# Prefetch depth of the activation groups in the sync engine's load schedule

A Trainium2 kernel in raw Bass, reviewed for correctness before it was run.

## The reference

~~~python
import numpy as np
import jax
import jax.numpy as jnp
def _softmax(x, axis=-1):
    return jax.nn.softmax(x, axis=axis)
def _gelu(x):
    return jax.nn.gelu(x, approximate=True)
def _silu(x):
    return jax.nn.silu(x)
def _sigmoid(x):
    return jax.nn.sigmoid(x)
def _layernorm(x, axis=-1, eps=1e-05):
    m = jnp.mean(x, axis=axis, keepdims=True)
    v = jnp.var(x, axis=axis, keepdims=True)
    return (x - m) / jnp.sqrt(v + eps)
def _scatter_add(tgt, idx, src, axis=0):
    return tgt.at[idx].add(src)
def _segment_sum(src, seg, n):
    return jax.ops.segment_sum(src, seg, n)
kernel_name = 'mk_cond_resid_d2_seqx_r2_60581c'
def setup_inputs(seed: int=0):
    np.random.seed(seed)
    _w = jnp.asarray
    def _rec_inputs():
        import jax
        import jax.numpy as jnp
        _rk = jax.random.key(seed)
        x = -7.109e-05 + 0.9999 * jax.random.normal(jax.random.fold_in(_rk, 1), (8, 512, 2048), jnp.float32)
        _lenS = 512 - jax.random.randint(jax.random.fold_in(_rk, 7), (8,), 0, max(1, 512 // 4) + 1, jnp.int32)
        _lenS2 = 512 - jax.random.randint(jax.random.fold_in(_rk, 8), (8,), 0, max(1, 512 // 4) + 1, jnp.int32)
        itok_B_4_50 = jax.random.randint(jax.random.fold_in(_rk, 11), (8,), 4, 51, jnp.int32)
        itok_B_0_23 = jax.random.randint(jax.random.fold_in(_rk, 12), (8,), 0, 24, jnp.int32)
        return (x, itok_B_4_50, itok_B_0_23)
    x, itok_B_4_50, itok_B_0_23 = _rec_inputs()
    def _L0_cond_setup():
        import jax, jax.numpy as jnp
        import numpy as np
        RANK = 16
        ALPHA = 16.0
        SCALING = ALPHA / RANK
        key = jax.random.key(seed)
        k1, k2, k3, k4 = jax.random.split(key, 4)
        batch, n_tok, d_in, d_out, n_adapters, rank = (8, 1024, 2048, 2048, 64, RANK)
        x = jax.random.normal(k1, (batch, n_tok, d_in), dtype=jnp.float32)
        A = jax.random.normal(k2, (n_adapters, d_out, rank), dtype=jnp.float32) * 0.02
        B = jax.random.normal(k3, (n_adapters, rank, d_in), dtype=jnp.float32)
        adapter_ids = jax.random.randint(k4, (batch,), 0, n_adapters, dtype=jnp.int32)
        return {'x': x, 'A': A, 'B': B, 'adapter_ids': adapter_ids}
    _L0_cond_all = _L0_cond_setup()
    _L0_cond_in = {k: v for k, v in _L0_cond_all.items() if k in ('A', 'B')}
    del _L0_cond_all
    def _L1_cond_setup():
        import jax, jax.numpy as jnp
        import numpy as np
        R = 16
        ALPHA = 32
        SCALING = ALPHA / R
        SLOTS = 32
        IN_F = 2048
        OUT_F = 2048
        B, T = (8, 512)
        key = jax.random.key(seed)
        k1, k2, k3, k4, k5, k6 = jax.random.split(key, 6)
        x = jax.random.normal(k1, (B, T, IN_F), dtype=jnp.float32)
        adapter_mapping = jax.random.randint(k2, (B,), 0, SLOTS, dtype=jnp.int32)
        W = jax.random.normal(k3, (OUT_F, IN_F), dtype=jnp.float32) * 0.02
        b = jax.random.normal(k4, (OUT_F,), dtype=jnp.float32) * 0.02
        lora_As = jax.random.normal(k5, (SLOTS, IN_F, R), dtype=jnp.float32) * 0.02
        lora_Bs = jax.random.normal(k6, (SLOTS, R, OUT_F), dtype=jnp.float32) * 0.02
        return {'x': x, 'adapter_mapping': adapter_mapping, 'W': W, 'b': b, 'lora_As': lora_As, 'lora_Bs': lora_Bs}
    _L1_cond_all = _L1_cond_setup()
    _L1_cond_in = {k: v for k, v in _L1_cond_all.items() if k in ('W', 'b', 'lora_As', 'lora_Bs')}
    del _L1_cond_all
    return {'x': x, 'itok_B_4_50': itok_B_4_50, 'itok_B_0_23': itok_B_0_23, 'L0_cond_A': _L0_cond_in['A'], 'L0_cond_B': _L0_cond_in['B'], 'L1_cond_W': _L1_cond_in['W'], 'L1_cond_b': _L1_cond_in['b'], 'L1_cond_lora_As': _L1_cond_in['lora_As'], 'L1_cond_lora_Bs': _L1_cond_in['lora_Bs']}
def reference(x, itok_B_4_50, itok_B_0_23, L0_cond_A, L0_cond_B, L1_cond_W, L1_cond_b, L1_cond_lora_As, L1_cond_lora_Bs):
    import jax
    import jax.numpy as jnp
    def _L0_cond_ref(x, A, B, adapter_ids):
        import jax, jax.numpy as jnp
        import numpy as np
        RANK = 16
        ALPHA = 16.0
        SCALING = ALPHA / RANK
        B_req = B[adapter_ids]
        A_req = A[adapter_ids]
        Bx = jnp.einsum('bni,bri->bnr', x, B_req)
        out = jnp.einsum('bnr,bor->bno', Bx, A_req)
        return out * SCALING
    def _L1_cond_ref(x, adapter_mapping, W, b, lora_As, lora_Bs):
        import jax, jax.numpy as jnp
        import numpy as np
        R = 16
        ALPHA = 32
        SCALING = ALPHA / R
        SLOTS = 32
        IN_F = 2048
        OUT_F = 2048
        B, T = (8, 512)
        base_out = jnp.einsum('bti,oi->bto', x, W) + b
        A = lora_As[adapter_mapping]
        Bm = lora_Bs[adapter_mapping]
        lora_h = jnp.einsum('bti,bir->btr', x, A)
        lora_out = jnp.einsum('btr,bro->bto', lora_h, Bm)
        return base_out + lora_out * SCALING
    x = x + _L0_cond_ref(x, L0_cond_A, L0_cond_B, itok_B_4_50)
    x = x + _L1_cond_ref(x, itok_B_0_23, L1_cond_W, L1_cond_b, L1_cond_lora_As, L1_cond_lora_Bs)
    return x
_drawn_inputs = setup_inputs
def setup_inputs(seed=0):
    import zlib
    import numpy as np
    out = dict(_drawn_inputs(seed))
    spreads = {}
    factors = {'L1_cond_b': 8.0}
    for name, (base, spread) in spreads.items():
        noise = np.random.default_rng([zlib.crc32(name.encode()), seed]).standard_normal(out[name].shape)
        drawn = base * np.exp(spread * noise) if base else spread * noise
        out[name] = jnp.asarray(drawn.astype(out[name].dtype))
    for name, factor in factors.items():
        out[name] = (out[name] * factor).astype(out[name].dtype)
    return out
~~~

## The kernel before

This version passed the check below.

~~~python
from contextlib import ExitStack
import concourse.bass as bass
from concourse import mybir
F32 = mybir.dt.float32
F32R = mybir.dt.float32r
I32 = mybir.dt.int32
ALU = mybir.AluOpType
ACT = mybir.ActivationFunctionType
P = 128
NB = 8
T = 512
D = 2048
C = D // P
R = 16
REP = P // R
Q = 4
QC = C // Q
SCALE1 = 32.0 / R
XG = 2
XSLOTS = 4
DMA = 16
X_PAIRS = 2
Y_PAIR = 3
PAIRS = C // 2
WINDOWS = C // 2
GROUPS = [slice(32 * g, 32 * (g + 1)) for g in range(4)]
HALVES = [slice(0, P // 2), slice(P // 2, P)]
def build(nc, x, ids0, ids1, a0, a0_down, b0, w, bias, a1, b1, eye, copies_of, out):
    with ExitStack() as ctx:
        def sb(name, shape, dt):
            return ctx.enter_context(nc.sbuf_tensor(name, shape, dt))
        def bank(name):
            return ctx.enter_context(nc.psum_tensor(name, [P, T], F32))
        def sem(name):
            return ctx.enter_context(nc.semaphore(name))
        act_hi = [sb(f"act_hi{i}", [P, C, T], F32R) for i in range(2)]
        act_lo = [sb(f"act_lo{i}", [P, C, T], F32R) for i in range(2)]
        x_stage = sb("x_stage", [P, XSLOTS, XG, T], F32)
        y_sum = sb("y_sum", [P, 2, T], F32)
        w_raw = [sb(f"w_raw{i}", [P, C + 1, P], F32) for i in range(2)]
        w_hi = sb("w_hi", [P, C + 1, P], F32R)
        w_lo = sb("w_lo", [P, C, P], F32R)
        b0_raw = sb("b0_raw", [P, C, R], F32)
        a1_raw = sb("a1_raw", [P, C, R], F32)
        a0_raw = sb("a0_raw", [P, C, R], F32)
        down = sb("down", [P, C, 4, 2, R], F32R)
        cross = sb("cross", [P, 4, 2, R], F32R)
        cross_small = sb("cross_small", [R, R], F32)
        copier = sb("copier", [R, P], F32)
        up0_raw = sb("up0_raw", [P, D], F32)
        up0 = sb("up0", [P, 2, 2, P], F32R)
        identity_raw = y_sum[:, 0, 0:P]
        identity = sb("identity", [P, P], F32R)
        rank0 = sb("rank0", [P, T], F32R)
        rank1 = [sb(f"rank1_{i}", [P, T], F32R) for i in range(2)]
        out_stage = [sb(f"out_stage{i}", [P, T], F32) for i in range(2)]
        bias_sb = sb("bias_sb", [P, C], F32)
        ids_sb = sb("ids_sb", [1, 2, NB], I32)
        acc = [bank(f"acc{i}") for i in range(2)]
        up_ps = [bank(f"up_ps{i}") for i in range(4)]
        down_ps = bank("down_ps")
        cross_ps = bank("cross_ps")
        ids_loaded = sem("ids_loaded")
        bias_loaded = sem("bias_loaded")
        identity_loaded = sem("identity_loaded")
        w_loaded = [sem(f"w_loaded{i}") for i in range(2)]
        x_loaded = [sem(f"x_loaded{i}") for i in range(XSLOTS)]
        x_rest_loaded = [sem(f"x_rest_loaded{i}") for i in range(XSLOTS)]
        b0_loaded = sem("b0_loaded")
        a1_loaded = sem("a1_loaded")
        a0_loaded = sem("a0_loaded")
        up0_loaded = sem("up0_loaded")
        w_hi_ready = sem("w_hi_ready")
        w_ready = sem("w_ready")
        quarter_done = sem("quarter_done")
        out_part = sem("out_part")
        out_ready = sem("out_ready")
        out_stored = [sem(f"out_stored{i}") for i in range(2)]
        x_hi_ready = sem("x_hi_ready")
        x_ready = sem("x_ready")
        down_hi_ready = sem("down_hi_ready")
        down_ready = sem("down_ready")
        down_done = sem("down_done")
        cross_done = sem("cross_done")
        cross_read = sem("cross_read")
        copies_done = sem("copies_done")
        copier_loaded = sem("copier_loaded")
        cross_hi_ready = sem("cross_hi_ready")
        cross_ready = sem("cross_ready")
        cross_zeroed = sem("cross_zeroed")
        rank1_done = sem("rank1_done")
        rank0_hi_ready = sem("rank0_hi_ready")
        rank0_ready = sem("rank0_ready")
        rank1_hi_ready = sem("rank1_hi_ready")
        rank1_ready = sem("rank1_ready")
        up0_hi_ready = sem("up0_hi_ready")
        up0_ready = sem("up0_ready")
        up0_done = sem("up0_done")
        y_part = sem("y_part")
        y_sum_ready = sem("y_sum_ready")
        y_hi_ready = sem("y_hi_ready")
        y_ready = sem("y_ready")
        block = ctx.enter_context(nc.Block())
        def first_x_stage(g):
            if g < XSLOTS:
                return x_stage[:, g], x_loaded[g]
            g -= XSLOTS
            half = w_raw[g // 2][:, 0:C, :].rearrange("p (g i k) f -> p g i (k f)", g=2, i=XG)
            return half[:, g % 2], x_rest_loaded[g]
        def f32(ap):
            return ap.bitcast(F32)
        def batches(eng, batch):
            with eng.Fori(0, NB // 2 - 1) as i:
                batch(2 * i, 0, True)
                batch(2 * i + 1, 1, True)
            batch(NB - 2, 0, True)
            batch(NB - 1, 1, False)
        @block.sync
        def _(sp):
            def load_w(n, o, s, k, first=False):
                if not first:
                    sp.wait_ge(w_ready, Q * (2 * k + s - 1))
                sp.dma_start(w_raw[s][:, 0:C, :],
                             w[bass.ds(o, 1)].rearrange("u p c f -> (u p) c f")).then_inc(w_loaded[s], DMA)
                a = sp.value_load(ids_sb[0:1, 1, bass.ds(n, 1)], min_val=0, max_val=b1.shape[0] - 1)
                sp.dma_start(
                    w_raw[s][:, C, :],
                    b1[bass.ds(a, 1), bass.ds(o, 1)].rearrange("u v r f -> (u v) r f")
                    .broadcast_to([REP, R, P])).then_inc(w_loaded[s], DMA)
            def load_x(m, g, first=False):
                if not first:
                    sp.wait_ge(x_ready, C * m + XG * (g - XSLOTS + 1))
                dst, loaded = first_x_stage(g) if first else (x_stage[:, g % XSLOTS], x_loaded[g % XSLOTS])
                sp.dma_start(dst, x[bass.ds(m, 1), :, XG * g:XG * (g + 1)]
                             .rearrange("u p c t -> (u p) c t")).then_inc(loaded, DMA)
            def store(n, j, s):
                t = C * n + 2 * j + s
                sp.wait_ge(out_ready, t + 1)
                sp.dma_start(out[bass.ds(t, 1)].rearrange("u p t -> (u p) t"),
                             out_stage[s][:, :]).then_inc(out_stored[s], DMA)
            def adapter(layer, m, table):
                a = sp.value_load(ids_sb[0:1, layer, bass.ds(m, 1)], min_val=0, max_val=table.shape[0] - 1)
                return table[bass.ds(a, 1)]
            def load_down(m, first=False):
                source = adapter(0, m, b0)
                if not first:
                    sp.wait_ge(down_ready, m)
                sp.dma_start(b0_raw[:, :, :], source.rearrange("u p c r -> (u p) c r")).then_inc(b0_loaded, DMA)
                source = adapter(1, m, a1)
                if not first:
                    sp.wait_ge(cross_done, m)
                sp.dma_start(a1_raw[:, :, :], source.rearrange("u p c r -> (u p) c r")).then_inc(a1_loaded, DMA)
                source = adapter(0, m, a0_down)
                sp.dma_start(a0_raw[:, :, :], source.rearrange("u p c r -> (u p) c r")).then_inc(a0_loaded, DMA)
            def load_up0(m, first=False):
                source = adapter(0, m, a0)
                if not first:
                    sp.wait_ge(up0_ready, WINDOWS * m)
                sp.dma_start(up0_raw[:, :], source.broadcast_to([REP, R, D]))\
                  .then_inc(up0_loaded, DMA)
            sp.dma_start(ids_sb[:, 0, :], ids0).then_inc(ids_loaded, DMA)
            sp.dma_start(ids_sb[:, 1, :], ids1).then_inc(ids_loaded, DMA)
            for g in range(2):
                load_x(0, g, first=True)
            sp.wait_ge(ids_loaded, 2 * DMA)
            load_down(0, first=True)
            for g in range(2, C // XG):
                load_x(0, g, first=True)
            load_up0(0, first=True)
            sp.dma_start(identity_raw, eye).then_inc(identity_loaded, DMA)
            sp.dma_start(copier[:, :], copies_of).then_inc(copier_loaded, DMA)
            sp.wait_ge(x_ready, 3 * C // 4)
            load_w(0, 0, 0, 0, first=True)
            sp.wait_ge(x_ready, C)
            load_w(0, 1, 1, 0, first=True)
            sp.dma_start(bias_sb[:, :], bias).then_inc(bias_loaded, DMA)
            for g in range(2):
                load_x(1, g)
            load_down(1)
            load_up0(1)
            def batch(n, par, ahead):
                m = n + 1
                def pair(j, x_groups=((), ()), fresh=False):
                    for s in range(2):
                        if not fresh:
                            load_w(n, 2 * (j + 1) + s, s, PAIRS * n + j + 1)
                        elif ahead:
                            load_w(m, s, s, PAIRS * m)
                        for g in x_groups[s]:
                            load_x(m, g)
                        store(n, j, s)
                if ahead:
                    pair(0, ((2, 3), (4, 5)))
                    pair(1, ((6, 7), ()))
                    with sp.Fori(2, PAIRS - 1) as j:
                        pair(j)
                else:
                    with sp.Fori(0, PAIRS - 1) as j:
                        pair(j)
                more = not isinstance(n, int)
                if more:
                    load_down(n + 2)
                    load_up0(n + 2)
                pair(PAIRS - 1, fresh=True)
                if more:
                    for g in range(2):
                        load_x(n + 2, g)
            for s in range(2):
                sp.sem_inc(out_stored[s], DMA)
            batches(sp, batch)
            for s in range(2):
                sp.wait_ge(out_stored[s], DMA * (NB * PAIRS + 1))
        @block.tensor
        def _(pe):
            def multiply_quarter(s, q, par):
                for c in range(QC * q, QC * (q + 1)):
                    pe.matmul(acc[s][:, :], w_hi[:, c, :], act_hi[par][:, c, :], start=(c == 0), stop=False)
                    pe.matmul(acc[s][:, :], w_hi[:, c, :], act_lo[par][:, c, :], start=False, stop=False)
                    mm = pe.matmul(acc[s][:, :], w_lo[:, c, :], act_hi[par][:, c, :],
                                   start=False, stop=(c == C - 1))
                mm.then_inc(quarter_done, 1)
            def step(n, o, s, par, between={}):
                t = C * n + o
                pe.wait_ge(out_part, t + 1)
                for q in range(Q):
                    pe.wait_ge(w_ready, Q * t + q + 1)
                    if q == Q - 1:
                        pe.wait_ge(rank1_ready, n + 1)
                        pe.matmul(acc[s][:, :], w_hi[:, C, :], rank1[par][:, :], start=False, stop=False)
                    multiply_quarter(s, q, par)
                    if q in between:
                        between[q]()
            def down_project(m, par):
                pe.wait_ge(down_ready, m + 1)
                for c in range(C):
                    if c % QC == 0:
                        pe.wait_ge(x_ready, C * m + c + QC)
                    weights = down[:, c, :, :, :].rearrange("p g h r -> p (g h r)")
                    pe.matmul(down_ps[:, :], weights, act_hi[par][:, c, :], start=(c == 0), stop=False)
                    mm = pe.matmul(down_ps[:, :], weights, act_lo[par][:, c, :], start=False, stop=(c == C - 1))
                mm.then_inc(down_done, 1)
                pe.wait_ge(a0_loaded, DMA * (m + 1))
                pe.wait_ge(a1_loaded, DMA * (m + 1))
                for c in range(C):
                    mm = pe.matmul(cross_ps[0:R, 0:R], a0_raw[:, c, :], a1_raw[:, c, :],
                                   start=(c == 0), stop=(c == C - 1))
                mm.then_inc(cross_done, 1)
            def copy_cross(m):
                pe.wait_ge(cross_read, m + 1)
                pe.matmul(cross_ps[:, 0:R], copier[:, :], cross_small[:, :], start=True, stop=True)\
                  .then_inc(copies_done, 1)
            def add_cross(m):
                pe.wait_ge(rank0_ready, m + 1)
                pe.wait_ge(cross_ready, m + 1)
                pe.matmul(down_ps[:, :], cross[:, :, :, :].rearrange("p g h r -> p (g h r)"), rank0[:, :],
                          start=False, stop=True, skip_group_check=True).then_inc(rank1_done, 1)
            def up_project(m, i, s):
                k = 2 * i + s
                pe.wait_ge(rank0_ready, m + 1)
                pe.wait_ge(up0_ready, WINDOWS * m + k + 1)
                pe.wait_ge(y_part, C * m + 2 * (k - 1))
                for u in range(2):
                    pe.matmul(up_ps[2 * s + u][:, :], up0[:, s, u, :], rank0[:, :], start=True, stop=True)\
                      .then_inc(up0_done, 1)
            def first_up_project(k):
                pe.wait_ge(rank0_ready, 1)
                pe.wait_ge(up0_ready, k + 1)
                if k >= 2:
                    pe.wait_ge(y_ready, 2 * (k - 1))
                for u in range(2):
                    ps = up_ps[2 * (k % 2) + u]
                    pe.matmul(ps[:, :], up0[:, k % 2, u, :], rank0[:, :], start=True, stop=False)
                    pe.matmul(ps[:, :], identity[:, :], act_lo[0][:, 2 * k + u, :], start=False, stop=False)
                    pe.matmul(ps[:, :], identity[:, :], act_hi[0][:, 2 * k + u, :], start=False, stop=True)\
                      .then_inc(up0_done, 1)
            down_project(0, 0)
            first_up_project(0)
            pe.wait_ge(copier_loaded, DMA)
            copy_cross(0)
            first_up_project(1)
            add_cross(0)
            for q in range(Q):
                if q < Q - 1:
                    first_up_project(2 * q + 2)
                    first_up_project(2 * q + 3)
                pe.wait_ge(w_ready, q + 1)
                pe.wait_ge(y_ready, QC * (q + 1))
                if q == Q - 1:
                    pe.wait_ge(rank1_ready, 1)
                    pe.matmul(acc[0][:, :], w_hi[:, C, :], rank1[0][:, :], start=False, stop=False)
                multiply_quarter(0, q, 0)
            def batch(n, par, ahead, started=False):
                m = n + 1
                def pair(j, window=None):
                    for s in range(2):
                        up = {} if window is None else {1: lambda: up_project(m, window, s)}
                        step(n, 2 * j + s, s, par, up)
                if not ahead:
                    with pe.Fori(0, PAIRS) as j:
                        pair(j)
                    return
                if started:
                    step(n, 1, 1, par)
                    pair(1)
                else:
                    with pe.Fori(0, X_PAIRS) as j:
                        pair(j)
                step(n, 4, 0, par)
                down_project(m, 1 - par)
                step(n, 5, 1, par, {0: lambda: copy_cross(m), 1: lambda: add_cross(m)})
                with pe.Fori(0, PAIRS // 2) as i:
                    pair(Y_PAIR + i, window=i)
                pair(PAIRS - 1)
            batch(0, 0, True, started=True)
            batch(1, 1, True)
            with pe.Fori(1, NB // 2 - 1) as i:
                batch(2 * i, 0, True)
                batch(2 * i + 1, 1, True)
            batch(NB - 2, 0, True)
            batch(NB - 1, 1, False)
        @block.scalar
        def _(act):
            def split_w(q, s, k):
                if q == 0:
                    act.wait_ge(w_loaded[s], 2 * DMA * (k + 1))
                end = QC * (q + 1) + (q == Q - 1)
                act.activation(w_hi[:, QC * q:end, :], w_raw[s][:, QC * q:end, :], ACT.Copy)\
                   .then_inc(w_hi_ready, 1)
            def step(n, j, s, auxiliary=(), last=False):
                o = 2 * j + s
                t = C * n + o
                for q in range(Q):
                    if q < len(auxiliary) and auxiliary[q]:
                        auxiliary[q]()
                    if not last:
                        act.wait_ge(quarter_done, Q * t + q + 1)
                        split_w(q, 1 - s, PAIRS * n + j + s)
            def split_down(m, first=False):
                act.wait_ge(b0_loaded, DMA * (m + 1))
                act.wait_ge(a1_loaded, DMA * (m + 1))
                if not first:
                    act.wait_ge(down_done, m)
                for g in range(4):
                    ins = act.activation(down[:, :, g, 0, :], (b0_raw, a1_raw)[g // 2][:, :, :], ACT.Copy)
                ins.then_inc(down_hi_ready, 1)
            def split_x(c, source, loaded, k, par):
                act.wait_ge(loaded, DMA * (k + 1))
                act.activation(act_hi[par][:, bass.ds(c, 1), :].rearrange("p u t -> p (u t)"),
                               source, ACT.Copy).then_inc(x_hi_ready, 1)
            def split_rank0(m):
                act.wait_ge(down_done, m + 1)
                for rows in HALVES:
                    ins = act.activation(rank0[rows, :], down_ps[HALVES[0], :], ACT.Copy)
                ins.then_inc(rank0_hi_ready, 1)
            def read_cross(m):
                act.wait_ge(cross_done, m + 1)
                act.activation(cross_small[:, :], cross_ps[0:R, 0:R], ACT.Copy).then_inc(cross_read, 1)
            def split_cross(m, first=False):
                if first:
                    act.wait_ge(cross_zeroed, 1)
                act.wait_ge(copies_done, m + 1)
                act.activation(cross[:, 2:4, 0, :], cross_ps[:, 0:R].unsqueeze(1).broadcast_to([P, 2, R]),
                               ACT.Copy).then_inc(cross_hi_ready, 1)
            def split_rank1(m, par):
                act.wait_ge(rank1_done, m + 1)
                for rows in HALVES:
                    ins = act.activation(rank1[par][rows, :], down_ps[HALVES[1], :], ACT.Copy, scale=SCALE1)
                ins.then_inc(rank1_hi_ready, 1)
            def split_up0(m, i, s, first=False):
                k = 2 * i + s
                act.wait_ge(up0_loaded, DMA * (m + 1))
                if not first:
                    act.wait_ge(up0_done, C * m + 2 * (k - 1))
                act.activation(up0[:, s, :, :].rearrange("p c f -> p (c f)"),
                               up0_raw[:, bass.ds(2 * P * k, 2 * P)], ACT.Copy).then_inc(up0_hi_ready, 1)
            def split_y(m, i, s, par):
                for u in range(2):
                    c = 4 * i + 2 * s + u
                    act.wait_ge(y_sum_ready, C * (m - 1) + c + 1)
                    act.activation(act_hi[par][:, bass.ds(c, 1), :].rearrange("p u t -> p (u t)"),
                                   y_sum[:, u, :], ACT.Copy).then_inc(y_hi_ready, 1)
            def first_split_y(k):
                for c in range(2 * k, 2 * k + 2):
                    act.wait_ge(up0_done, c + 1)
                    act.activation(act_hi[0][:, c, :], up_ps[c % 4][:, :], ACT.Copy).then_inc(y_hi_ready, 1)
            def first_split_x(cs):
                for c in cs:
                    source, loaded = first_x_stage(c // XG)
                    split_x(c, source[:, c % XG, :], loaded, 0, 0)
            first_split_x(range(QC))
            split_down(0, first=True)
            first_split_x(range(QC, C))
            split_rank0(0)
            read_cross(0)
            act.wait_ge(identity_loaded, DMA)
            act.activation(identity[:, :], identity_raw, ACT.Copy)
            split_up0(0, 0, 0, first=True)
            split_up0(0, 0, 1, first=True)
            split_cross(0, first=True)
            split_w(0, 0, 0)
            for k in range(WINDOWS):
                first_split_y(k)
                if k + 2 < WINDOWS:
                    split_up0(0, (k + 2) // 2, k % 2)
                if k == 1:
                    split_rank1(0, 0)
                if k % 2 and k // 2 + 1 < Q:
                    split_w(k // 2 + 1, 0, 0)
            def batch(n, par, ahead):
                m, new = n + 1, 1 - par
                loads = C // XG // XSLOTS
                def pair(j, aux=None, last=False):
                    work = aux or (lambda s: ())
                    step(n, j, 0, work(0))
                    step(n, j, 1, work(1), last)
                def x_work(j):
                    def of_step(s):
                        return [(lambda i=i: split_x(8 * j + 4 * s + i,
                                                     x_stage[:, 2 * s + i // XG, i % XG, :],
                                                     x_loaded[2 * s + i // XG], loads * m + j - 1, new))
                                for i in range(4)]
                    return of_step
                def y_work(i):
                    def of_step(s):
                        return [lambda: split_up0(m, i, s), None, None, lambda: split_y(m, i, s, new)]
                    return of_step
                if not ahead:
                    with act.Fori(0, PAIRS - 1) as j:
                        pair(j)
                    pair(PAIRS - 1, last=True)
                    return
                split_down(m)
                with act.Fori(0, X_PAIRS) as j:
                    pair(j, x_work(j))
                step(n, 2, 0)
                split_rank0(m)
                read_cross(m)
                step(n, 2, 1, (None, lambda: split_cross(m), None, lambda: split_rank1(m, new)))
                with act.Fori(0, PAIRS // 2) as i:
                    pair(Y_PAIR + i, y_work(i))
                pair(PAIRS - 1)
            batches(act, batch)
        @block.vector
        def _(dve):
            def split_w(t, q, s):
                dve.wait_ge(w_hi_ready, Q * t + q + 1)
                if q == Q - 1:
                    lo = w_hi[HALVES[1], C, :]
                    dve.tensor_tensor(lo, w_raw[s][HALVES[1], C, :], f32(lo), ALU.subtract)
                cs = slice(QC * q, QC * (q + 1))
                dve.tensor_tensor(w_lo[:, cs, :], w_raw[s][:, cs, :], f32(w_hi[:, cs, :]), ALU.subtract)\
                   .then_inc(w_ready, 1)
            def half(tile, par, c):
                return tile[par][:, bass.ds(c, 1), :].rearrange("p u t -> p (u t)")
            def finish(n, j, s, par):
                o = 2 * j + s
                t = C * n + o
                dve.wait_ge(quarter_done, Q * (t + 1))
                dve.wait_ge(out_stored[s], DMA * (PAIRS * n + j + 1))
                dve.scalar_tensor_tensor(out=out_stage[s][:, :], in0=acc[s][:, :],
                                         scalar=bias_sb[:, bass.ds(o, 1)], in1=f32(half(act_hi, par, o)),
                                         op0=ALU.add, op1=ALU.add).then_inc(out_part, 1)
                dve.wait_ge(out_part, t + 3)
                dve.tensor_tensor(out_stage[s][:, :], out_stage[s][:, :], f32(half(act_lo, par, o)), ALU.add)\
                   .then_inc(out_ready, 1)
            def step(n, j, s, par, auxiliary=(), last=False):
                t = C * n + 2 * j + s
                for q in range(Q):
                    if q < len(auxiliary) and auxiliary[q]:
                        auxiliary[q]()
                    if not last:
                        split_w(t + 1, q, 1 - s)
                finish(n, j, s, par)
            def split_down(m):
                dve.wait_ge(down_hi_ready, m + 1)
                for g in range(4):
                    ins = dve.tensor_tensor(down[:, :, g, 1, :], (b0_raw, a1_raw)[g // 2][:, :, :],
                                            f32(down[:, :, g, 0, :]), ALU.subtract)
                ins.then_inc(down_ready, 1)
            def split_x(m, c, source, par):
                dve.wait_ge(x_hi_ready, C * m + c + 1)
                dve.tensor_tensor(half(act_lo, par, c), source, f32(half(act_hi, par, c)), ALU.subtract)\
                   .then_inc(x_ready, 1)
            def split_rank0(m):
                dve.wait_ge(rank0_hi_ready, m + 1)
                for g in (1, 3):
                    ins = dve.tensor_tensor(rank0[GROUPS[g], :], down_ps[GROUPS[1], :],
                                            f32(rank0[GROUPS[g], :]), ALU.subtract)
                ins.then_inc(rank0_ready, 1)
            def split_cross(m):
                dve.wait_ge(cross_hi_ready, m + 1)
                lo = cross[HALVES[1], 2:4, 0, :]
                dve.tensor_tensor(lo, cross_ps[HALVES[1], 0:R].unsqueeze(1).broadcast_to([P // 2, 2, R]),
                                  f32(lo), ALU.subtract).then_inc(cross_ready, 1)
            def split_rank1(m, par):
                dve.wait_ge(rank1_hi_ready, m + 1)
                for g in (1, 3):
                    lo = rank1[par][GROUPS[g], :]
                    ins = dve.scalar_tensor_tensor(out=lo, in0=down_ps[GROUPS[3], :], scalar=SCALE1,
                                                   in1=f32(lo), op0=ALU.mult, op1=ALU.subtract)
                ins.then_inc(rank1_ready, 1)
            def split_up0(m, i, s):
                k = 2 * i + s
                dve.wait_ge(up0_hi_ready, WINDOWS * m + k + 1)
                lo = up0[HALVES[1], s, :, :].rearrange("p c f -> p (c f)")
                dve.tensor_tensor(lo, up0_raw[HALVES[1], bass.ds(2 * P * k, 2 * P)], f32(lo), ALU.subtract)\
                   .then_inc(up0_ready, 1)
            def sum_y(m, i, s, par):
                for u in range(2):
                    c = 4 * i + 2 * s + u
                    dve.wait_ge(up0_done, C * m + c + 1)
                    dve.tensor_tensor(y_sum[:, u, :], up_ps[2 * s + u][:, :], f32(half(act_hi, par, c)),
                                      ALU.add).then_inc(y_part, 1)
                for u in range(2):
                    c = 4 * i + 2 * s + u
                    dve.wait_ge(y_part, C * m + c + 1)
                    dve.tensor_tensor(y_sum[:, u, :], y_sum[:, u, :], f32(half(act_lo, par, c)),
                                      ALU.add).then_inc(y_sum_ready, 1)
            def split_y(m, i, s, par):
                for u in range(2):
                    c = 4 * i + 2 * s + u
                    dve.wait_ge(y_hi_ready, C * m + c + 1)
                    dve.tensor_tensor(half(act_lo, par, c), y_sum[:, u, :], f32(half(act_hi, par, c)),
                                      ALU.subtract).then_inc(y_ready, 1)
            def first_split_y(k):
                for c in range(2 * k, 2 * k + 2):
                    dve.wait_ge(y_hi_ready, c + 1)
                    dve.tensor_tensor(act_lo[0][:, c, :], up_ps[c % 4][:, :], f32(act_hi[0][:, c, :]),
                                      ALU.subtract).then_inc(y_ready, 1)
            def first_split_x(cs):
                for c in cs:
                    split_x(0, c, first_x_stage(c // XG)[0][:, c % XG, :], 0)
            dve.sem_inc(out_part, 2)
            dve.sem_inc(y_part, C)
            dve.memset(f32(cross[:, :, :, :]), 0.0).then_inc(cross_zeroed, 1)
            first_split_x(range(QC))
            split_down(0)
            first_split_x(range(QC, C))
            split_rank0(0)
            split_up0(0, 0, 0)
            split_up0(0, 0, 1)
            split_cross(0)
            split_w(0, 0, 0)
            for k in range(WINDOWS):
                first_split_y(k)
                if k + 2 < WINDOWS:
                    split_up0(0, (k + 2) // 2, k % 2)
                if k == 1:
                    split_rank1(0, 0)
                if k % 2 and k // 2 + 1 < Q:
                    split_w(0, k // 2 + 1, 0)
            dve.wait_ge(bias_loaded, DMA)
            def batch(n, par, ahead):
                m, new = n + 1, 1 - par
                def pair(j, aux=None, last=False):
                    work = aux or (lambda s: ())
                    step(n, j, 0, par, work(0))
                    step(n, j, 1, par, work(1), last)
                def x_work(j):
                    return lambda s: [(lambda i=i: split_x(m, 8 * j + 4 * s + i,
                                                           x_stage[:, 2 * s + i // XG, i % XG, :], new))
                                      for i in range(4)]
                def y_work(i):
                    def of_step(s):
                        return [lambda: split_up0(m, i, s), None, lambda: sum_y(m, i, s, new),
                                lambda: split_y(m, i, s, new)]
                    return of_step
                if not ahead:
                    with dve.Fori(0, PAIRS - 1) as j:
                        pair(j)
                    pair(PAIRS - 1, last=True)
                    return
                split_down(m)
                with dve.Fori(0, X_PAIRS) as j:
                    pair(j, x_work(j))
                step(n, 2, 0, par)
                split_rank0(m)
                step(n, 2, 1, par, (None, lambda: split_cross(m), None, lambda: split_rank1(m, new)))
                with dve.Fori(0, PAIRS // 2) as i:
                    pair(Y_PAIR + i, y_work(i))
                pair(PAIRS - 1)
            batches(dve, batch)
def kernel(x, itok_B_4_50, itok_B_0_23, L0_cond_A, L0_cond_B, L1_cond_W, L1_cond_b,
           L1_cond_lora_As, L1_cond_lora_Bs):
    import numpy as np
    import concourse.bacc as bacc
    from concourse.bass_utils import run_bass_kernel_spmd
    def laid(a, shape, order):
        return np.ascontiguousarray(np.asarray(a).reshape(shape).transpose(order))
    n0, n1 = L0_cond_A.shape[0], L1_cond_lora_As.shape[0]
    arrays = {
        "x": laid(x, (NB, T, C, P), (0, 3, 2, 1)),
        "ids0": laid(itok_B_4_50, (1, NB), (0, 1)),
        "ids1": laid(itok_B_0_23, (1, NB), (0, 1)),
        "a0": laid(L0_cond_A, (n0, D, R), (0, 2, 1)),
        "a0_down": laid(L0_cond_A, (n0, C, P, R), (0, 2, 1, 3)),
        "b0": laid(L0_cond_B, (n0, R, C, P), (0, 3, 2, 1)),
        "w": laid(L1_cond_W, (C, P, C, P), (0, 3, 2, 1)),
        "bias": laid(L1_cond_b, (C, P), (1, 0)),
        "a1": laid(L1_cond_lora_As, (n1, C, P, R), (0, 2, 1, 3)),
        "b1": laid(L1_cond_lora_Bs, (n1, R, C, P), (0, 2, 1, 3)),
        "eye": np.eye(P, dtype=np.float32),
        "copies_of": np.tile(np.eye(R, dtype=np.float32), (1, REP)),
    }
    nc = bacc.Bacc("TRN2", target_bir_lowering=False, num_devices=1, dynamic_dma_scratch_size=1024)
    aps = [nc.dram_tensor(name, a.shape, mybir.dt.from_np(a.dtype), kind="ExternalInput").ap()
           for name, a in arrays.items()]
    out = nc.dram_tensor("out", (NB * C, P, T), F32, kind="ExternalOutput").ap()
    build(nc, *aps, out)
    got = run_bass_kernel_spmd(nc, [arrays], core_ids=[0]).results[0]["out"]
    return np.ascontiguousarray(got.reshape(NB, C, P, T).transpose(0, 3, 1, 2)).reshape(NB, T, D)
~~~

## The change

The change deepens the early prefetch of `x` from two channel groups to three. In the prologue, three groups of batch 0 are queued before the wait for the adapter ids. Three groups of batch 1, and at each batch's tail three groups of batch `n + 2`, are queued before the weight stream takes the DMA engines. The staging ring has four slots, so a third early group fits, and the splits on ScalarE and VectorE should find their data sooner.

~~~diff
--- before.py
+++ after.py
@@ -159,13 +159,13 @@
                 sp.dma_start(up0_raw[:, :], source.broadcast_to([REP, R, D]))\
                   .then_inc(up0_loaded, DMA)
             sp.dma_start(ids_sb[:, 0, :], ids0).then_inc(ids_loaded, DMA)
             sp.dma_start(ids_sb[:, 1, :], ids1).then_inc(ids_loaded, DMA)
-            for g in range(2):
+            for g in range(3):
                 load_x(0, g, first=True)
             sp.wait_ge(ids_loaded, 2 * DMA)
             load_down(0, first=True)
-            for g in range(2, C // XG):
+            for g in range(3, C // XG):
                 load_x(0, g, first=True)
             load_up0(0, first=True)
             sp.dma_start(identity_raw, eye).then_inc(identity_loaded, DMA)
             sp.dma_start(copier[:, :], copies_of).then_inc(copier_loaded, DMA)
@@ -173,9 +173,9 @@
             load_w(0, 0, 0, 0, first=True)
             sp.wait_ge(x_ready, C)
             load_w(0, 1, 1, 0, first=True)
             sp.dma_start(bias_sb[:, :], bias).then_inc(bias_loaded, DMA)
-            for g in range(2):
+            for g in range(3):
                 load_x(1, g)
             load_down(1)
             load_up0(1)
             def batch(n, par, ahead):
@@ -202,9 +202,9 @@
                     load_down(n + 2)
                     load_up0(n + 2)
                 pair(PAIRS - 1, fresh=True)
                 if more:
-                    for g in range(2):
+                    for g in range(3):
                         load_x(n + 2, g)
             for s in range(2):
                 sp.sem_inc(out_stored[s], DMA)
             batches(sp, batch)
~~~

## The check

The check is the build for the chip, then a run in the instruction-level simulator with its race detector on. The run must end, and the outputs must be finite and agree with the reference within bounds. The ways it can end:

A. it passes
B. a data race: two accesses to the same memory (SBUF, PSUM or DRAM) that nothing orders, a PSUM bank conflict among them
C. a semaphore race: a wait that different increments can meet, or an increment or clear that is not ordered with a wait and can change what the wait sees
D. deadlock or hang: instructions wait on each other for ever, whether the build finds the cycle, the simulator stops, or the run times out
E. NaN or inf turns up in an output or on the way
F. wrong values: finite, but they differ from the reference by more than the check allows
G. a read of memory that was never written or still holds another tile's data, or an access out of bounds
H. the build refuses the kernel: no space, an operand or instruction that the hardware rules do not allow, or a check of the builder such as low-precision accumulation
I. the chip stops the program with an error

## The review, before the run

Only SP's issue order changes, so the question is whether each `(m, g)` is still loaded exactly once and whether `x_loaded` still counts what ScalarE expects.

**Batch 0.** `range(3)` followed by `range(3, C // XG)` covers groups 0 to 7 once. These loads take no wait. Groups 0 to 3 go to `x_stage` and groups 4 to 7 to `w_raw`. Moving group 2 ahead of the ids wait is harmless. Safe.

**Slot reuse by the earlier load.** `load_x(1, 2)` waits for `x_ready >= 16 + 2*(2-4+1) = 14`, and SP has already waited for 16. For later `m` the value is `16m - 2`, which covers group 6 of the previous batch, the last user of slot 2. VectorE's `x_ready` follows `x_hi_ready`, so ScalarE's read is covered too. Safe.

**Group 2 of batches 1 to 7.** The batch body was not changed: `pair(0, ((2, 3), (4, 5)))` still calls `load_x(m, 2)`. With `for g in range(3): load_x(1, g)` in the prologue and `load_x(n + 2, g)` for three groups at the tail, group 2 is now loaded twice for every `m >= 1`.

The second call waits on the same `x_ready >= 16m - 2`, which already holds. The instructions between the two calls are `load_down(1)`, `load_up0(1)` and `load_w`. They wait on `down_ready`, `cross_done`, `up0_ready` and `w_ready`, and none of these follows from the completion of the first group-2 DMA.

The first consumer of that completion is ScalarE's `split_x(4, ...)` in step 1 of pair 0. SP does not wait for it before the second issue. So two DMAs write `x_stage[:, 2]` with no semaphore between them. The Trainium skill's DMA page says that sharing a queue does not order two DMAs.

In batch 0 the two issues are far apart in time but still unordered. For `m >= 2` they are nearly back to back, with only two weight DMAs between them. The bytes are identical, but a race detector does not compare values.

**Second DMA against the readers.** ScalarE waits for `DMA * (k + 1)` with `k = 2*1 + 0 - 1 = 1`, that is 32. The first copy alone can meet that: 16 from batch 0 plus 16. ScalarE and then VectorE may therefore read slot 2 while the second copy is still being written. This is another unordered pair.

**Semaphore counts on `x_loaded[2]`.** Before the change the sequence was 16 (batch 0), 32 (group 2), 48 (group 6). Now it is 16, 32, 48 (duplicate), 64 (group 6). The `j = 1` wait for group 6 of `m = 1` is for 48, and the duplicate meets it. ScalarE may then read slot 2 before group 6 lands.

For `m = 2` the waits are 64 and 80. Group 6 of `m = 1` already supplies 64, and the drift grows by 16 per batch. The wait for 32 is also one that either of two outstanding DMAs can meet, which is a semaphore race in its own right. That wait comes after the second DMA has been issued, so the overlapping writes come first.

**Deadlock.** The extra increments only make waits pass earlier, and no SP wait asks for more than VectorE produces. When the tail runs, `x_ready` has already reached `16(n + 2)`. Closed.

**Other slots.** Groups 0, 1 and 3 to 7 are still loaded once, and `x_loaded[0]`, `[1]` and `[3]` keep their counts. Weight, adapter, PSUM and output semaphores are untouched. Shapes, dtypes and SBUF size do not change, so the build has nothing new to refuse.

**Numerics.** Without a detector, the duplicate carries the same values and group 6 is issued about a step before its read. The values might even come out right, so wrong values would be a later symptom.

**Least trusted place:** the unchanged `pair(0, ((2, 3), (4, 5)))` beside the new `range(3)` prefetches. The list should have begun at group 3. The main doubt is whether the detector names the overlapping accesses to slot 2 or the shared semaphore first.

A 1%, B 66%, C 26%, D 1%, E 0.5%, F 4%, G 0.5%, H 0.5%, I 0.5%
Forecast: B

## The result

The version failed with a data race.

~~~text
RaceCondition: Single-core race (core 0)
WRITE(x_stage) without proper synchronization with prior op WRITE(x_stage) that updates x_loaded2 to 32, but this WRITE only waited on x_loaded2 >= 16. Both are SDMA packets (numbered per (queue, engine) ring, over the whole run, in the order their producers registered them): prior is packets on HWDGE queue of SP (qSPDynamicHW) engines 0,1,2,3,4,5,6,7,8,9,10,11,12,13,14,15 (#23 on engine 0); current is packets on HWDGE queue of SP (qSPDynamicHW) engines 0,1,2,3,4,5,6,7,8,9,10,11,12,13,14,15 (#30 on engine 0): same ring (engine 0), but no packet from #23 up to (not including) #30 carries DMB or [cut]
Prior Instruction I-161 :  SP DMACopy wait:S[x_ready]>=14 out=[dt.float32@x_stage_set+2048:[[4096, 128], [1, 1024]]] in=[dt.float32@x_set+1050624:[[8192, 128], [1, 1024]]] queue=qSPDynamicHW mode=Copy oob_is_err=True cce_op=AluOpType.bypass single_packet=False ant_dge_precooked=True  update:S[x_loaded2]+=16
Current Instruction I-277 :  SP DMACopy out=[dt.float32@x_stage_set+2048:[[4096, 128], [1, 1024]], R64[SP_bcreg0_lo:SP_bcreg0_hi]] in=[dt.float32@x_set:R[SP_tmp_275][[8192, 128], [1, 1024]], R64[SP_bcreg0_lo:SP_bcreg0_hi]] queue=qSPDynamicHW mode=Copy oob_is_err=True cce_op=AluOpType.bypass single_packet=False ant_dge_precooked=True  update:S[x_loaded2]+=16
~~~

## The repair

A later version passed the same check. Against the failing version:

~~~diff
--- before.py
+++ after.py
@@ -174,7 +174,7 @@
             sp.wait_ge(x_ready, C)
             load_w(0, 1, 1, 0, first=True)
             sp.dma_start(bias_sb[:, :], bias).then_inc(bias_loaded, DMA)
-            for g in range(3):
+            for g in range(2):
                 load_x(1, g)
             load_down(1)
             load_up0(1)
@@ -203,7 +203,7 @@
                     load_up0(n + 2)
                 pair(PAIRS - 1, fresh=True)
                 if more:
-                    for g in range(3):
+                    for g in range(2):
                         load_x(n + 2, g)
             for s in range(2):
                 sp.sem_inc(out_stored[s], DMA)
~~~

## Which parts matter

Each of these was run through the same check:

- only the part of the repair at lines 177 to 177 (from `for g in range(3):`) of the failing version: failed with a data race, as before
- only the part of the repair at lines 206 to 206 (from `for g in range(3):`) of the failing version: failed with a data race, as before

## Why

The fault is that group 2 of every batch from 1 to 7 is loaded twice. The change raised two early loops to `for g in range(3):`, one around `load_x(1, g)` and one around `load_x(n + 2, g)`. The batch body still says `pair(0, ((2, 3), (4, 5)))`, which calls `load_x(m, 2)` again. The prologue loop makes the duplicate for `m = 1`. The tail loop runs for n = 0 to 5 and makes it for m = 2 to 7.

The tool's message can be counted out.

- **The prior write.** I-161 reads `x_set+1050624`, which is 1048576 (one batch of 128 × 16 × 512) plus 2048. That is `x[1]`, group 2. It writes `x_stage_set+2048`, which is slot 2, and waits for `x_ready` at 14 = 16 + 2·(2 − 4 + 1). It is therefore the prologue's `load_x(1, 2)`.
- **Its number.** Take SP's DMAs in code order from 0, one packet each on engine 0. They are ids 0–1, x 2–4, adapters 5–7, x 8–12, up0 13, eye 14, copier 15, weights 16–19, bias 20 and `load_x(1, 0..2)` 21–23. I-161 is #23, as printed.
- **The current write.** Next come `load_down(1)` 24–26, `load_up0(1)` 27 and the first `load_w` of `pair(0, …)` 28–29. Then #30 is `load_x(1, 2)` once more, into the same slot.

The second call's wait gives no protection. Its threshold is again 14, and SP has already waited for `x_ready` at 16. That value shows that batch 0's data, slot 2's included, was consumed, and nothing about the first copy, so the tool says the write "only waited on x_loaded2 >= 16". The first copy's completion is `x_loaded2` at 32. ScalarE first waits for that in step 1 of pair 0, and nothing SP waits for before #30 depends on it. Both packets are on the same ring, but the tool finds no barrier between them.

The duplicate also shifts the semaphore. ScalarE waits for 32 and 48 in batch 1, and for 64 and 80 in batch 2. Slot 2 now reaches 32 (group 2), 48 (its duplicate) and 64 (group 6) in batch 1. The wait for 48 no longer proves that group 6 has landed, and from batch 2 on even the group-2 wait is met by an older load. The printed message does not concern this.

The repair returns both loops to `range(2)`. Each group of batches 1 to 7 is then loaded once, by the prologue or tail for 0 and 1 and by the batch body for 2 to 7. The increments match `DMA * (k + 1)` again. This is a cure, because the duplicate transfer itself is gone.

Both lines are needed. With only line 177 repaired, the tail still loads group 2 early for batches 2 to 7. With only line 206 repaired, the prologue still does so for batch 1. Each of these runs failed with a data race. Their messages are not printed, so which pair of writes each one named is not settled.

The regrouping of batch 0's loads into `range(3)` and `range(3, C // XG)` stays in the passing version and is harmless.

Keeping the deeper prefetch and changing the body to `pair(0, ((3,), (4, 5)))` should also load each group once (not run). The evidence does not settle whether the failing version would have given wrong values with the detector off.

## On a chip

It could do harm on a chip. The Trainium skill's DMA page says that transfers on one queue or engine are not ordered in their writes, and that two DMAs in flight on one semaphore can satisfy a wait before the data has landed. The two copies carry the same bytes, so the damage would come from the shifted `x_loaded[2]` count, which lets ScalarE read slot 2 before group 6 (or, from batch 2 on, group 2) is there, or from a late duplicate landing over group 6; no chip run is shown.

## The review in hindsight

The review was right in both letter and cause. The deciding step was reading the changed loops against an unchanged line: "The batch body was not changed: `pair(0, ((2, 3), (4, 5)))` still calls `load_x(m, 2)`." From there it checked that the second call's `x_ready` threshold already held. It also listed what SP does between the two issues: `load_down(1)`, `load_up0(1)` and `load_w`. Those are exactly the packets #24 to #29 in the tool's numbering.

It ranked the two symptoms correctly. The overlapping writes are exposed when the second DMA is issued, before ScalarE's wait for 32 comes into play, and the detector reported the write against the write.

Its arithmetic for the shifted `x_loaded[2]` counts agrees with the code, though no printed message concerns them. No real flaw stands out.

## What to carry to other kernels

When a prefetch loop is lengthened, list every place that issues the same load and check that each (batch, group) pair is still issued exactly once. A ring-slot wait that proves the previous occupant was consumed says nothing about a second load of the new occupant, and the Trainium skill's DMA page rules out relying on the shared queue for order. Recount the slot's completion semaphore as well, since one extra transfer puts the count ahead of every later wait on it. A range that is repeated in a prologue and in a loop tail has to agree with the loop body in both places, as the two partial repairs here showed.
